# Masked cross-attention, then shared and top-2 routed experts, over eight batches

A Trainium2 kernel in raw Bass, and a series of changes to it. Each change is traced through the code, then its result is given.

The kernel normalises `X`, projects q, k and v through the PSUM bank `MIS`, and forms masked attention for 16 units of 8 heads, each handled as two groups of 4 heads. Queries and keys are split into bfloat16 parts, sent through DRAM into three `QK` slots, and used twice: `scores_max` finds row maxima in banks 0 and 1, and `attend` forms the scores with the maximum subtracted, exponentiates them into `E` and accumulates in bank `AVB`. `move` and `finish_unit` gather the result in `A`, scale it by reciprocal row sums and add it to `X`. A second part runs a shared expert and eight routed experts over four blocks of `X`. Each engine runs its own queue sorted by an emission time, and explicit semaphores order the engines against each other.

## The inputs

The reference program's inputs, by name, type and shape:

~~~text
x: float32 [8, 256, 512]
ctx_2048: float32 [8, 256, 512]
mask_Bx1x2048_fk1: float32 [8, 1, 512]
L0_xattn_Wq: float32 [256, 256]
L0_xattn_bq: float32 [256]
L0_xattn_Wk: float32 [256, 256]
L0_xattn_bk: float32 [256]
L0_xattn_Wv: float32 [256, 256]
L0_xattn_bv: float32 [256]
L0_ffn_router_w: float32 [8, 512]
L0_ffn_shared_gate: float32 [352, 512]
L0_ffn_shared_up: float32 [352, 512]
L0_ffn_shared_down: float32 [512, 352]
L0_ffn_w_gate: float32 [8, 352, 512]
L0_ffn_w_up: float32 [8, 352, 512]
L0_ffn_w_down: float32 [8, 512, 352]
~~~

## The kernel

This version passes the check below.

~~~python
import concourse.bass as bass
from concourse import mybir
from contextlib import ExitStack
F32 = mybir.dt.float32
BF = mybir.dt.bfloat16
U32 = mybir.dt.uint32
I32 = mybir.dt.int32
ALU = mybir.AluOpType
ACT = mybir.ActivationFunctionType
AX = mybir.AxisListType
B = 8
T = 512
NU = 16
NG = 32
NE = 8
NX = 105
NK = 108
QP = (0, 0, 1, 1, 0, 2)
KP = (0, 1, 0, 1, 2, 0)
SP = (0, .4, 2.0, 2.8)
STP = (.8, 1.2, 1.6, 2.4)
AVP = 3.2
IW = (128, 128, 96)
class Queue:
    def __init__(self):
        self.items = []
    def at(self, when, emit):
        self.items.append((when, len(self.items), emit))
    def run(self, eng):
        for _, _, emit in sorted(self.items, key=lambda x: x[:2]):
            emit(eng)
class Chain:
    def __init__(self, sem):
        self.sem, self.n = sem, 0
    def step(self, eng, ins):
        ins.then_inc(self.sem, 1)
        self.n += 1
        eng.wait_ge(self.sem, self.n)
def xattn_moe(nc, x, ctx, mask, maskc, wqkv, bqk, bv, sg, su, sd, wg, wu, wd, out):
    prt = nc.dram_tensor("scr_parts", (NU, 2, 128, 3, T), BF, kind="Internal").ap()
    auxq = nc.dram_tensor("scr_auxq", (B, 9, T), BF, kind="Internal").ap()
    auxk = nc.dram_tensor("scr_auxk", (B, 12, T), BF, kind="Internal").ap()
    sums = nc.dram_tensor("scr_sums", (NU, 8, T), F32, kind="Internal").ap()
    recs = nc.dram_tensor("scr_recs", (NU, 128, 32), F32, kind="Internal").ap()
    stack = ExitStack()
    with stack:
        def sb(name, shape, dt):
            return stack.enter_context(nc.sbuf_tensor(name, shape, dt))
        def sem(name):
            return stack.enter_context(nc.semaphore(name))
        X = sb("X", [128, 16, T], F32)
        ident = sb("ident", [128, 128], F32)
        identb = sb("identb", [128, 128], BF)
        SW = sb("SW", [128, 4384], F32)
        sgw = SW[:, 0:1440].rearrange("p (k i) -> p k i", k=4)
        suw = SW[:, 1440:2848].rearrange("p (k i) -> p k i", k=4)
        sdw = SW[:, 2848:4384].rearrange("p (k i) -> p k i", k=3)
        W0 = sb("W0", [128, 4352], BF)
        QK = sb("QK", [128, 3, 2, 8, T], BF)
        E = sb("E", [128, 4, 4, T], F32)
        VT = sb("VT", [128, 2, 4, 16, 32], F32)
        CT = sb("CT", [128, 2, 2, T], F32)
        XN = sb("XN", [128, 2, 2, T], F32)
        WQ = sb("WQ", [128, 3, 2, 256], F32)
        PT = sb("PT", [128, 2, 3, T], BF)
        FB = sb("FB", [128, 2, T], F32)
        T1 = sb("T1", [128, T], F32)
        MB = sb("MB", [128, 2, T], F32)
        U = sb("U", [128, 2, T], F32)
        A = sb("A", [128, T], F32)
        RB = sb("RB", [128, T], F32)
        bvB = sb("bvB", [128, 256], F32)
        bqkc = sb("bqkc", [128, 4], F32)
        smc = sb("smc", [128, 32], F32)
        TM = sb("TM", [128, B, 32], F32)
        zero = sb("zero", [128, 1], F32)
        mhalf = sb("mhalf", [128, 4], F32)
        MX = sb("MX", [128, 2, 16], F32)
        NR = sb("NR", [128, 16], F32)
        NMP = sb("NMP", [128, 2, 4, 12], BF)
        NT = sb("NT", [12, T], BF)
        SM = sb("SM", [128, 32], F32)
        RC = sb("RC", [128, 32], F32)
        ST6 = sb("ST6", [128, 4, 6], F32)
        MV = sb("MV", [128, 4, 2], F32)
        VE = sb("VE", [128, 4], F32)
        R0 = sb("R0", [128, 4], F32)
        RT = sb("RT", [128, 4], F32)
        RR = sb("RR", [128, 2, 4], F32)
        NMR = sb("NMR", [128, 2, 4], F32)
        iotai = sb("iotai", [128, 8], I32)
        iotaf = sb("iotaf", [128, 8], F32)
        LT = sb("LT", [128, 4, 8], F32)
        LE = sb("LE", [128, 4, 8], F32)
        LM = sb("LM", [128, 4], F32)
        LS = sb("LS", [128, 4], F32)
        M8 = sb("M8", [128, 4, 8], F32)
        IX = sb("IX", [128, 4, 8], U32)
        IF = sb("IF", [128, 4, 2], F32)
        C1 = sb("C1", [128, 4, 8], F32)
        CB = sb("CB", [128, 4, 8], F32)
        PS = stack.enter_context(nc.psum_tensor("PS", [128, 8, T], F32))
        AVB, MIS = 6, 7
        misb = PS[0:12, MIS, :].bitcast(BF)
        qkf = QK[:, :, :, :, :].rearrange("p a b c d -> p (a b c d)")
        ef = E[:, :, :, :].rearrange("p a b c -> p (a b c)")
        efb = ef.bitcast(BF)
        vtf = VT[:, :, :, :, :].rearrange("p a b c d -> p (a b c d)")
        WB = [W0[:, :]] + [qkf[:, 4352 * i:4352 * (i + 1)] for i in range(5)] \
            + [efb[:, 4352 * i:4352 * (i + 1)] for i in range(2)]
        wgw = [w[:, 0:1408].rearrange("p (k i) -> p k i", k=4) for w in WB]
        wuw = [w[:, 1408:2816].rearrange("p (k i) -> p k i", k=4) for w in WB]
        wdw = [w[:, 2816:4352].rearrange("p (k i) -> p k i", k=3) for w in WB]
        yT = [ef[:, 4352:6400].rearrange("p (k n) -> p k n", k=4),
              vtf[:, 0:2048].rearrange("p (k n) -> p k n", k=4)]
        yTb = [ef[:, 6400:7424].bitcast(BF).rearrange("p (k n) -> p k n", k=4),
               vtf[:, 2048:3072].bitcast(BF).rearrange("p (k n) -> p k n", k=4)]
        TH = vtf[:, 3072:4096].rearrange("p (a n) -> p a n", a=2)
        Y = [CT[:, :, :, :].rearrange("p a b n -> p (a b) n"), XN[:, :, :, :].rearrange("p a b n -> p (a b) n")]
        HS = WQ[:, :, :, :].rearrange("p a b n -> p a (b n)")
        HE = PT
        LG = NR
        LG = FB[0:8, 0, :]
        def qb(u):
            return (u % 3 - 1) % 3
        s = {n: sem(n) for n in (
            "w", "sw", "msk", "ax", "axw", "id", "vt1", "cst", "S", "mx", "nm", "nmt", "nmc", "ST", "ex", "av",
            "ave", "mm", "me", "qk", "vv", "vs", "fr", "pt", "sr", "rc", "rw", "rb", "a", "lnA", "lnP", "lnB", "xn",
            "dch", "pch", "ach", "gu", "te", "th", "h", "lg", "dn", "de", "ba", "y", "le", "rx", "out", "c1")}
        s_x = [sem(f"x{i}") for i in range(B)]
        s_ct = [sem(f"ct{i}") for i in range(2)]
        s_mb = [sem(f"mb{i}") for i in range(2)]
        s_pw = [sem(f"pw{i}") for i in range(2)]
        s_ld = [sem(f"ld{i}") for i in range(3)]
        s_nl = [sem(f"nl{i}") for i in range(2)]
        s_u = [sem(f"u{i}") for i in range(2)]
        s_we = [sem(f"we{i}") for i in range(NE)]
        pe, act, dve, pool, sp = (Queue() for _ in range(5))
        dch, pch = Chain(s["dch"]), Chain(s["pch"])
        uses = []
        for w in range(NU):
            uses += [(w - 3 + 8.6 / 32, ("q", w)), (w - 3 + 16.6 / 32, ("k", w)), (w - 2 + 28.6 / 32, ("v", w))]
        for g in range(NG):
            uses.append(((g // 2 - 1 + 24.5 / 32) if g % 2 == 0 else (g // 2 + 4.5 / 32), ("n", g)))
        uses.sort()
        mi = {name: i for i, (_, name) in enumerate(uses)}
        mt = {name: t for t, name in uses}
        def sp_setup(e):
            e.dma_start(X[:, 0:2, :], x[0].rearrange("(o p) t -> p o t", p=128)).then_inc(s_x[0], 16)
            e.dma_start(WQ[:, :, :, :], wqkv).then_inc(s["w"], 16)
            e.dma_start(bqkc[:, :], bqk).then_inc(s["w"], 16)
            e.dma_start(CT[:, 0, :, :], ctx[0].rearrange("(o p) t -> p o t", p=128)).then_inc(s_ct[0], 16)
            e.dma_start(MB[:, 0, :], mask[0:1, :].broadcast_to([128, T])).then_inc(s_mb[0], 16)
            e.dma_start(A[0:8, :], mask).then_inc(s["msk"], 16)
            e.dma_start(bvB[:, :], bv.broadcast_to([128, 256])).then_inc(s["cst"], 16)
            e.dma_start(smc[:, :], maskc).then_inc(s["cst"], 16)
            for b in range(1, B):
                e.dma_start(X[:, 2 * b:2 * b + 2, :],
                            x[b].rearrange("(o p) t -> p o t", p=128)).then_inc(s_x[b], 16)
                if b == 1:
                    e.dma_start(CT[:, 1, :, :], ctx[1].rearrange("(o p) t -> p o t", p=128)).then_inc(s_ct[1], 16)
                    e.dma_start(MB[:, 1, :], mask[1:2, :].broadcast_to([128, T])).then_inc(s_mb[1], 16)
                    e.wait_ge(s["ax"], 1)
                    e.dma_start(auxq.rearrange("b r t -> b (r t)"),
                                ef[0:8, 0:2304].bitcast(BF))\
                        .then_inc(s["axw"], 16)
                    e.dma_start(auxk.rearrange("b r t -> b (r t)"),
                                ef[0:8, 2304:5376].bitcast(BF))\
                        .then_inc(s["axw"], 16)
            m8 = mask.rearrange("b (c t) -> b c t", t=32)
            for b in range(B):
                e.dma_start(TM[:, b, :], m8[b:b + 1].broadcast_to([8, 16, 32])).then_inc(s["cst"], 16)
            e.dma_start(SW[:, 0:1440], sg).then_inc(s["sw"], 16)
            e.dma_start(SW[:, 1440:2848], su).then_inc(s["sw"], 16)
            e.dma_start(SW[:, 2848:4384], sd).then_inc(s["sw"], 16)
        sp.at(-20, sp_setup)
        def load_expert(i):
            def emit(e):
                e.dma_start(WB[i][:, 0:1408], wg[i]).then_inc(s_we[i], 16)
                e.dma_start(WB[i][:, 1408:2816], wu[i]).then_inc(s_we[i], 16)
                e.dma_start(WB[i][:, 2816:4352], wd[i]).then_inc(s_we[i], 16)
            return emit
        def pool_setup(e):
            e.memset(mhalf[:, :], -0.5)
            e.memset(zero[:, :], 0.0)
            e.memset(ident[:, :], 0.0).then_inc(s["id"], 1)
            e.wait_ge(s["id"], 1)
            e.affine_select(out=ident[:, :], in_=ident[:, :], compare_op=ALU.not_equal, fill=1.0, base=0,
                            pattern=[[-1, 128]], channel_multiplier=1).then_inc(s["id"], 1)
            e.memset(identb[:, :], 0.0).then_inc(s["id"], 1)
            e.wait_ge(s["id"], 3)
            e.affine_select(out=identb[:, :], in_=identb[:, :], compare_op=ALU.not_equal, fill=1.0, base=0,
                            pattern=[[-1, 128]], channel_multiplier=1).then_inc(s["id"], 1)
            e.iota(iotai[:, :], [[1, 8]], base=0, channel_multiplier=0).then_inc(s["id"], 1)
            e.wait_ge(s["id"], 5)
            e.tensor_copy(iotaf[:, :], iotai[:, :]).then_inc(s["id"], 1)
        pool.at(-20, pool_setup)
        def dve_setup(e):
            e.memset(VT[:, :, :, :, :], 1.0).then_inc(s["vt1"], 1)
        dve.at(-15, dve_setup)
        def dve_aux(e):
            e.wait_ge(s["msk"], 16)
            m = A[0:8, :]
            aq = ef[0:8, 0:2304].bitcast(BF)
            ak = ef[0:8, 2304:5376].bitcast(BF)
            a, c, r = (ef[0:8, 5376 + 512 * i:5888 + 512 * i] for i in range(3))
            def row(buf, i):
                return buf[:, i * T:(i + 1) * T]
            dch.step(e, e.tensor_scalar(a, m, -1.0, -1000.0, ALU.add, ALU.mult))
            dch.step(e, e.tensor_scalar(c, m, -1.0, 1000000.0, ALU.add, ALU.mult))
            for src, buf, places in ((a, aq, ((0,), (1,), (2,))), (m, aq, ((3, 4, 7), (5, 6), (8,))),
                                     (c, ak, ((3, 5, 8), (4, 6), (7,)))):
                for n, where in enumerate(places):
                    for i in where:
                        dch.step(e, e.tensor_copy(row(buf, i), src))
                    if n < 2:
                        dch.step(e, e.tensor_tensor(r, src, row(buf, where[0]), ALU.subtract))
                        src = r
            e.memset(ak[:, 0:3 * T], -1000.0)
            dch.step(e, e.memset(ak[:, 9 * T:12 * T], 1.0))
            e.memset(NR[0:1, 0:1], 0.0).then_inc(s["ax"], 1)
        dve.at(-10, dve_aux)
        def norm(n, tA, tP, tB, tN):
            k = 2 if n < 8 else 4
            x0 = 2 * n if n < 8 else 4 * (n - 8)
            def stage_a(e):
                if n < 8:
                    e.wait_ge(s_x[n], 16)
                else:
                    e.wait_ge(s["a"], 4 * (n - 7))
                if n:
                    e.wait_ge(s["lnB"], n)
                for i in range(k):
                    dch.step(e, e.bn_stats(ST6[:, i, :], X[:, x0 + i, :]))
                for i in range(k):
                    ins = e.bn_aggr(MV[:, i, :], ST6[:, i, :])
                dch.step(e, ins)
                e.tensor_scalar(VE[:, 0:k], MV[:, 0:k, 1], 1e-5, None, ALU.add).then_inc(s["lnA"], 1)
            def stage_p(e):
                e.wait_ge(s["lnA"], n + 1)
                if n:
                    e.wait_ge(s["lnB"], n)
                e.tensor_tensor(R0[:, 0:k], VE[:, 0:k], mhalf[:, 0:k], ALU.pow).then_inc(s["lnP"], 1)
            def stage_b(e):
                e.wait_ge(s["lnP"], n + 1)
                if n >= 2:
                    e.wait_ge(s["xn"], n - 1)
                r, t, rr = R0[:, 0:k], RT[:, 0:k], RR[:, n % 2, 0:k]
                dch.step(e, e.tensor_tensor(t, r, r, ALU.mult))
                dch.step(e, e.tensor_tensor(t, t, VE[:, 0:k], ALU.mult))
                dch.step(e, e.tensor_scalar(t, t, -0.5, 1.5, ALU.mult, ALU.add))
                dch.step(e, e.tensor_tensor(rr, r, t, ALU.mult))
                e.scalar_tensor_tensor(NMR[:, n % 2, 0:k], MV[:, 0:k, 0], -1.0, rr, ALU.mult, ALU.mult)\
                    .then_inc(s["lnB"], 1)
            def normalise(e):
                e.wait_ge(s["lnB"], n + 1)
                if n < 8:
                    if n >= 2:
                        e.wait_ge(s["mm"], mi["q", 2 * n - 3] + 1)
                    dst = XN[:, n % 2, :, :]
                else:
                    if n >= 10:
                        e.wait_ge(s["gu"], tuse[n - 10] + 1)
                        e.wait_ge(s["ba"], n - 9)
                    else:
                        e.wait_ge(s["mm"], len(uses))
                    dst = Y[n % 2]
                for i in range(k):
                    ins = e.activation(dst[:, i, :], X[:, x0 + i, :], ACT.Identity,
                                       bias=NMR[:, n % 2, i:i + 1], scale=RR[:, n % 2, i:i + 1])
                ins.then_inc(s["xn"], 1)
            dve.at(tA, stage_a)
            pool.at(tP, stage_p)
            dve.at(tB, stage_b)
            act.at(tN, normalise)
        def project_qk(w, i):
            b, o = w // 2, w % 2
            name = ("qk"[i], w)
            t0 = mt[name]
            def mm(kt):
                def emit(e):
                    if kt == 0:
                        e.wait_ge(s["me"], mi[name])
                        if i == 0:
                            e.wait_ge(s["xn"], b + 1)
                        else:
                            e.wait_ge(s_ct[b % 2], 16 * (b // 2 + 1))
                        if w == 0:
                            e.wait_ge(s["w"], 32)
                    src = XN[:, b % 2, kt, :] if i == 0 else CT[:, b % 2, kt, :]
                    ins = e.matmul(PS[:, MIS, :], WQ[:, i, kt, 128 * o:128 * o + 128], src,
                                   start=(kt == 0), stop=(kt == 1))
                    if kt == 1:
                        ins.then_inc(s["mm"], 1)
                return emit
            pe.at(t0, mm(0))
            pe.at(t0 + 4 / 32, mm(1))
            def evac(e):
                e.wait_ge(s["mm"], mi[name] + 1)
                if w:
                    e.wait_ge(s["fr"], 2 * w - 1 + i)
                if w == 0 and i == 0:
                    e.wait_ge(s["w"], 32)
                    e.activation(bqkc[:, 0:2], bqkc[:, 0:2], ACT.Copy, scale=0.25).then_inc(s["c1"], 1)
                    e.wait_ge(s["c1"], 1)
                e.activation(FB[:, i, :], PS[:, MIS, :], ACT.Identity, bias=bqkc[:, 2 * i + o:2 * i + o + 1],
                             scale=1.0 if i else 0.25)\
                    .then_inc(s["me"], 1)
            act.at(t0 + 5.2 / 32, evac)
            def split(e):
                e.wait_ge(s["me"], mi[name] + 1)
                e.wait_ge(s_mb[b % 2], 16 * (b // 2 + 1))
                if w == 0 and i == 0:
                    e.wait_ge(s["id"], 6)
                if 2 * w + i:
                    e.wait_ge(s["pt"], 2 * w + i)
                e.tensor_tensor(T1[:, :], FB[:, i, :], MB[:, b % 2, :], ALU.mult).then_inc(s["fr"], 1)
                e.wait_ge(s["fr"], 2 * w + i + 1)
                if w:
                    e.wait_ge(s_pw[i], 16 * w)
                z = zero[:, 0:1].broadcast_to([128, T])
                pch.step(e, e.tensor_tensor(PT[:, i, 0, :], T1[:, :], z, ALU.add))
                pch.step(e, e.tensor_tensor(T1[:, :], T1[:, :], PT[:, i, 0, :], ALU.subtract))
                pch.step(e, e.tensor_tensor(PT[:, i, 1, :], T1[:, :], z, ALU.add))
                e.tensor_tensor(PT[:, i, 2, :], T1[:, :], PT[:, i, 1, :], ALU.subtract).then_inc(s["pt"], 1)
            pool.at(t0 + 5.5 / 32, split)
            def write(e):
                e.wait_ge(s["pt"], 2 * w + i + 1)
                e.dma_start(prt[w, i], PT[:, i, :, :]).then_inc(s_pw[i], 16)
            sp.at(t0 + 15 / 32, write)
        def load_unit(w):
            b = w // 2
            def emit(e):
                e.wait_ge(s_pw[0], 16 * (w + 1))
                e.wait_ge(s_pw[1], 16 * (w + 1))
                if w >= 3:
                    e.wait_ge(s["ST"], 16 * (w - 2))
                if w == 0:
                    e.wait_ge(s["axw"], 32)
                done = s_ld[w % 3]
                for i, parts in ((0, QP), (1, KP)):
                    dst = QK[:, qb(w), i, :, :]
                    src = prt[w, i].rearrange("(h d) r t -> r d h t", d=16)
                    for j in range(6):
                        e.dma_start(dst[16 * j:16 * j + 16], src[parts[j]]).then_inc(done, 16)
                e.dma_start(QK[96:105, qb(w), 0, :, :],
                            auxq[b].rearrange("r (o t) -> r o t", o=1).broadcast_to([9, 8, T])).then_inc(done, 16)
                e.dma_start(QK[96:108, qb(w), 1, :, :],
                            auxk[b].rearrange("r (o t) -> r o t", o=1).broadcast_to([12, 8, T])).then_inc(done, 16)
            sp.at(w - 2 + 1 / 32, emit)
        def project_v(w):
            b, half = w // 2, w % 2
            name = ("v", w)
            t0 = mt[name]
            def mm(j):
                def emit(e):
                    if j == 0:
                        e.wait_ge(s["me"], mi[name])
                        e.wait_ge(s_ct[b % 2], 16 * (b // 2 + 1))
                    st = 2 * half + j
                    for kt in range(2):
                        ins = e.matmul(PS[:, MIS, 256 * j:256 * j + 256], CT[:, b % 2, kt, 128 * st:128 * st + 128],
                                       WQ[:, 2, kt, :], start=(kt == 0), stop=(kt == 1))
                    if j == 1:
                        ins.then_inc(s["mm"], 1)
                return emit
            pe.at(t0, mm(0))
            pe.at(t0 + 4 / 32, mm(1))
            def evac(e):
                e.wait_ge(s["mm"], mi[name] + 1)
                if w == 0:
                    e.wait_ge(s["cst"], 32 + 16 * B)
                    e.wait_ge(s["vt1"], 1)
                if b >= 2:
                    e.wait_ge(s["av"], 16 * (b - 1))
                for j in range(2):
                    ins = e.tensor_tensor(VT[:, b % 2, 2 * half + j, :, 0:16],
                                          PS[:, MIS, 256 * j:256 * j + 256].rearrange("p (h d) -> p h d", d=16),
                                          bvB[:, :].rearrange("p (h d) -> p h d", d=16), ALU.add)
                    if j == 0:
                        ins.then_inc(s["vv"], 1)
                ins.then_inc(s["me"], 1)
            dve.at(t0 + 5.2 / 32, evac)
            def scale(e):
                e.wait_ge(s["vv"], w + 1)
                e.wait_ge(s["me"], mi[name] + 1)
                for j in range(2):
                    st = 2 * half + j
                    v = VT[:, b % 2, st, :, 0:16]
                    m = smc[:, 4 * b + st:4 * b + st + 1].rearrange("p (a c) -> p a c", a=1).broadcast_to([128, 16, 16])
                    ins = e.tensor_tensor(v, v, m, ALU.mult)
                    ins.then_inc(s["vs"], 1)
            pool.at(t0 + 5.5 / 32, scale)
        def load_ctx(b):
            def emit(e):
                e.wait_ge(s["mm"], mi["v", 2 * b - 3] + 1)
                e.dma_start(CT[:, b % 2, :, :], ctx[b].rearrange("(o p) t -> p o t", p=128)).then_inc(s_ct[b % 2], 16)
                e.wait_ge(s["fr"], 4 * b - 4)
                e.dma_start(MB[:, b % 2, :], mask[b:b + 1, :].broadcast_to([128, T])).then_inc(s_mb[b % 2], 16)
            sp.at(mt["v", 2 * b - 3] + 4 / 32, emit)
        def scores_max(g):
            u, h0 = g // 2, 4 * (g % 2)
            t0 = g / 2 - 1
            for n in range(16):
                hh, tt = n // 4, n % 4
                N = 16 * g + n
                def mm(e, hh=hh, tt=tt, n=n, N=N):
                    if n == 0 and g % 2 == 0:
                        e.wait_ge(s_ld[u % 3], 14 * 16 * (u // 3 + 1))
                    if N >= 2:
                        e.wait_ge(s["mx"], N - 1)
                    e.matmul(PS[:, N % 2, :], QK[0:NX, qb(u), 0, h0 + hh, 128 * tt:128 * tt + 128],
                             QK[0:NX, qb(u), 1, h0 + hh, :], start=True, stop=True).then_inc(s["S"], 1)
                def mx(e, hh=hh, tt=tt, n=n, N=N):
                    e.wait_ge(s["S"], N + 1)
                    e.tensor_reduce(MX[:, g % 2, 4 * tt + hh:4 * tt + hh + 1], PS[:, N % 2, :], AX.X, ALU.max)\
                        .then_inc(s["mx"], 1)
                pe.at(t0 + (n - n % 4 + SP[n % 4]) / 32, mm)
                dve.at(t0 + (n + .9) / 32, mx)
            def split(e):
                e.wait_ge(s["mx"], 16 * (g + 1))
                if g:
                    e.wait_ge(s["nm"], g)
                else:
                    e.wait_ge(s["ax"], 1)
                if g >= 2:
                    e.wait_ge(s["mm"], mi["n", g - 2] + 1)
                p = NMP[:, g % 2, :, :]
                r = NR[:, :].rearrange("p (t h) -> p t h", t=4)
                dch.step(e, e.tensor_scalar(NR[:, :], MX[:, g % 2, :], -1.0, None, ALU.mult))
                dch.step(e, e.tensor_copy(p[:, :, 0:4], r))
                dch.step(e, e.tensor_tensor(r, r, p[:, :, 0:4], ALU.subtract))
                dch.step(e, e.tensor_copy(p[:, :, 4:8], r))
                e.tensor_tensor(p[:, :, 8:12], r, p[:, :, 4:8], ALU.subtract).then_inc(s["nm"], 1)
            dve.at(t0 + 16.5 / 32, split)
            def turn(e):
                e.wait_ge(s["me"], mi["n", g])
                e.wait_ge(s["nm"], g + 1)
                if g == 0:
                    e.wait_ge(s["id"], 4)
                for tt in range(4):
                    ins = e.transpose(misb[:, 128 * tt:128 * tt + 128], NMP[:, g % 2, tt, :], identb[:, :])
                ins.then_inc(s["mm"], 1)
            pe.at(mt["n", g], turn)
            def evac(e):
                e.wait_ge(s["mm"], mi["n", g] + 1)
                if g:
                    e.wait_ge(s_nl[(g - 1) % 2], 16 * ((g - 1) // 2 + 1))
                e.activation(NT[:, :], misb[:, 0:T], ACT.Copy).then_inc(s["me"], 1)
                e.wait_ge(s["me"], mi["n", g] + 1)
                e.wait_ge(s_ld[u % 3], 14 * 16 * (u // 3 + 1))
                e.dma_start(QK[NX:NK, qb(u), 0, h0:h0 + 4, :], NT[:, :]).then_inc(s_nl[g % 2], 16)
            act.at(mt["n", g] + 1.2 / 32, evac)
        def attend(g):
            u, h0, b = g // 2, 4 * (g % 2), g // 4
            t0 = g / 2
            for st in range(4):
                for hh in range(4):
                    k = 16 * g + 4 * st + hh
                    xi = k // 2
                    def mm(e, st=st, hh=hh, k=k, xi=xi):
                        if st == 0 and hh == 0:
                            e.wait_ge(s_nl[g % 2], 16 * (g // 2 + 1))
                        if k % 2 == 0 and xi >= 2:
                            e.wait_ge(s["ex"], xi - 1)
                        ins = e.matmul(PS[:, 2 + 2 * (xi % 2) + k % 2, :],
                                       QK[0:NK, qb(u), 1, h0 + hh, 128 * st:128 * st + 128],
                                       QK[0:NK, qb(u), 0, h0 + hh, :], start=True, stop=True)
                        if k % 2 == 1:
                            ins.then_inc(s["ST"], 1)
                    pe.at(t0 + (4 * st + STP[hh]) / 32, mm)
                for j in range(2):
                    xi = 8 * g + 2 * st + j
                    def ex(e, st=st, j=j, xi=xi):
                        e.wait_ge(s["ST"], xi + 1)
                        if 4 * g + st >= 4:
                            e.wait_ge(s["av"], 4 * g + st - 3)
                        elif xi == 0:
                            e.wait_ge(s["axw"], 32)
                        bank = 2 + 2 * (xi % 2)
                        e.activation(E[:, st, 2 * j:2 * j + 2, :], PS[:, bank:bank + 2, :], ACT.Exp)\
                            .then_inc(s["ex"], 1)
                    act.at(t0 + (4 * st + 2 * j + 2) / 32, ex)
                def av(e, st=st):
                    e.wait_ge(s["ex"], 2 * (4 * g + st) + 2)
                    if st == 0:
                        if g:
                            e.wait_ge(s["ave"], g)
                        if g % 4 == 0:
                            e.wait_ge(s["vs"], 4 * (b + 1))
                    for hh in range(4):
                        ins = e.matmul(PS[32 * hh:32 * hh + 32, AVB, :],
                                       VT[:, b % 2, st, 4 * (g % 4) + hh, :], E[:, st, hh, :],
                                       start=(st == 0), stop=(st == 3))
                    ins.then_inc(s["av"], 1)
                pe.at(t0 + (4 * st + 4 + AVP) / 32, av)
            def evac(e):
                e.wait_ge(s["av"], 4 * g + 4)
                if g >= 2:
                    e.wait_ge(s_u[g % 2], 80 * (g // 2))
                e.activation(U[:, g % 2, :], PS[:, AVB, :], ACT.Copy).then_inc(s["ave"], 1)
            act.at(t0 + 20.2 / 32, evac)
            def move(e):
                e.wait_ge(s["ave"], g + 1)
                if g % 2 == 0 and u:
                    e.wait_ge(s["a"], u)
                if u == 0 and g == 0:
                    e.wait_ge(s["ax"], 1)
                for hh in range(4):
                    r = 64 * (g % 2) + 16 * hh
                    e.dma_start(A[r:r + 16, :], U[32 * hh:32 * hh + 16, g % 2, :]).then_inc(s_u[g % 2], 16)
                e.dma_start(sums[u, h0:h0 + 4], U[16:128:32, g % 2, :]).then_inc(s_u[g % 2], 16)
            sp.at(t0 + 21.5 / 32, move)
        def finish_unit(u):
            b, o = u // 2, u % 2
            t0 = u + 1 + 6 / 32
            def read(e):
                e.wait_ge(s_u[0], 80 * (u + 1))
                e.wait_ge(s_u[1], 80 * (u + 1))
                if u:
                    e.wait_ge(s["rc"], u)
                e.dma_start(SM[:, :], sums[u].rearrange("h (c t) -> (h c) t", t=32)).then_inc(s["sr"], 16)
            sp.at(t0 + 3 / 32, read)
            def recip(e):
                e.wait_ge(s["sr"], 16 * (u + 1))
                if u:
                    e.wait_ge(s["rw"], 16 * u)
                if u == 0:
                    e.wait_ge(s["cst"], 32 + 16 * B)
                dch.step(e, e.reciprocal(RC[:, :], SM[:, :]))
                e.tensor_tensor(RC[:, :], RC[:, :], TM[:, b, :], ALU.mult).then_inc(s["rc"], 1)
            dve.at(t0 + 8 / 32, recip)
            def spread(e):
                e.wait_ge(s["rc"], u + 1)
                e.dma_start(recs[u], RC[:, :]).then_inc(s["rw"], 16)
                e.wait_ge(s["rw"], 16 * (u + 1))
                if u:
                    e.wait_ge(s["a"], u)
                e.dma_start(RB[:, :], recs[u].rearrange("(h o c) t -> h o (c t)", o=1, c=16)
                            .broadcast_to([8, 16, T])).then_inc(s["rb"], 16)
            sp.at(t0 + 9.5 / 32, spread)
            def add(e):
                e.wait_ge(s["rb"], 16 * (u + 1))
                e.wait_ge(s_u[0], 80 * (u + 1))
                e.wait_ge(s_u[1], 80 * (u + 1))
                e.wait_ge(s["xn"], b + 1)
                pch.step(e, e.tensor_tensor(RB[:, :], A[:, :], RB[:, :], ALU.mult))
                e.tensor_tensor(X[:, u, :], X[:, u, :], RB[:, :], ALU.add).then_inc(s["a"], 1)
            pool.at(t0 + 16 / 32, add)
        norm(0, -12, -12, -11, -11)
        for b in range(1, B):
            norm(b, 2 * b - 5 + .70, 2 * b - 5 + .75, 2 * b - 4 + .31, 2 * b - 4 + .40)
        for w in range(NU):
            project_qk(w, 0)
            project_qk(w, 1)
            project_v(w)
            load_unit(w)
        for b in range(2, B):
            load_ctx(b)
        for g in range(NG):
            scores_max(g)
            attend(g)
        for u in range(NU):
            finish_unit(u)
        pool.at(-2, load_expert(0))
        guq, der = [], []
        seq = []
        def T_(blk, j):
            seq.append(("T", blk, j))
        def G_(blk, z, it):
            seq.append(("G", blk, z, it))
        def D_(blk, z, nt):
            seq.append(("D", blk, z, nt))
        for blk in range(4):
            if blk == 0:
                T_(0, 0)
                T_(0, 1)
                for it in range(3):
                    G_(0, 0, it)
            seq.append(("R", blk))
            D_(blk, 0, 0)
            G_(blk, 1, 0)
            D_(blk, 0, 1)
            G_(blk, 1, 1)
            D_(blk, 0, 2)
            G_(blk, 1, 2)
            D_(blk, 0, 3)
            for z in range(1, 9):
                if z < 8:
                    nxt = [(blk, z + 1, i) for i in range(3)]
                else:
                    nxt = [(blk + 1, 0, i) for i in range(3)] if blk < 3 else []
                if z == 7 and blk < 3:
                    T_(blk + 1, 0)
                    T_(blk + 1, 1)
                for nt in range(4):
                    if nt < len(nxt):
                        G_(*nxt[nt])
                    D_(blk, z, nt)
        guq = [q for q in seq if q[0] in "TG"]
        gi = {q: i for i, q in enumerate(guq)}
        tq = {q: i for i, q in enumerate([q for q in guq if q[0] == "T"])}
        hq = {q: i for i, q in enumerate([q for q in guq if q[0] == "G"])}
        dq = {q: i for i, q in enumerate([q for q in seq if q[0] in "RD"])}
        tuse = {blk: gi["T", blk, 1] for blk in range(4)}
        def wait_pair(e, q):
            i = gi[q] - 2
            if i < 0:
                return
            p = guq[i]
            if p[0] == "T":
                e.wait_ge(s["te"], tq[p] + 1)
            else:
                e.wait_ge(s["h"], hq[p] + 1)
        base = 17.0
        dt_ = 1 / 32
        for n, item in enumerate(seq):
            t0 = base + n * dt_
            if item[0] == "T":
                _, blk, j = item
                pair = 2 * (gi[item] % 2)
                def f(e, blk=blk, j=j, pair=pair, item=item):
                    if blk == 0 and j == 0:
                        e.wait_ge(s["mx"], 16 * NG)
                        e.wait_ge(s["ex"], 8 * NG)
                        e.wait_ge(s["ave"], NG)
                        e.wait_ge(s["me"], len(uses))
                    wait_pair(e, item)
                    e.wait_ge(s["xn"], 8 + blk + 1)
                    for k in (2 * j, 2 * j + 1):
                        for nt in range(4):
                            ins = e.transpose(PS[:, pair + k % 2, 128 * nt:128 * nt + 128],
                                              Y[blk % 2][:, nt, 128 * k:128 * k + 128], ident[:, :])
                    ins.then_inc(s["gu"], 1)
                pe.at(t0, f)
                def f(e, blk=blk, j=j, pair=pair, item=item):
                    e.wait_ge(s["gu"], gi[item] + 1)
                    if blk == 0 and j == 0:
                        e.wait_ge(s["av"], 4 * NG)
                    if blk >= 2:
                        e.wait_ge(s["gu"], gi["G", blk - 2, 8, 2] + 1)
                    e.activation(yT[blk % 2][:, 2 * j:2 * j + 2, :], PS[:, pair:pair + 2, :], ACT.Copy)
                    e.activation(yTb[blk % 2][:, 2 * j:2 * j + 2, :], PS[:, pair:pair + 2, :], ACT.Copy)\
                        .then_inc(s["te"], 1)
                act.at(t0 + .5 * dt_, f)
            elif item[0] == "G":
                _, blk, z, it = item
                pair = 2 * (gi[item] % 2)
                w = IW[it]
                def f(e, blk=blk, z=z, it=it, pair=pair, w=w, item=item):
                    wait_pair(e, item)
                    if z == 0:
                        e.wait_ge(s["te"], 2 * (blk + 1))
                        if blk == 0:
                            e.wait_ge(s["sw"], 48)
                        wg_, wu_, y = sgw, suw, yT[blk % 2]
                    else:
                        if blk == 0 and it == 0:
                            e.wait_ge(s_we[z - 1], 48)
                        wg_, wu_, y = wgw[z - 1], wuw[z - 1], yTb[blk % 2]
                    wg2 = w + 8 if z == 0 and it == 2 else w
                    for k in range(4):
                        e.matmul(PS[0:wg2, pair, :], wg_[:, k, 128 * it:128 * it + wg2], y[:, k, :],
                                 start=(k == 0), stop=(k == 3))
                    for k in range(4):
                        ins = e.matmul(PS[0:w, pair + 1, :], wu_[:, k, 128 * it:128 * it + w], y[:, k, :],
                                       start=(k == 0), stop=(k == 3))
                    ins.then_inc(s["gu"], 1)
                pe.at(t0, f)
                def f(e, blk=blk, z=z, it=it, pair=pair, w=w, item=item):
                    e.wait_ge(s["gu"], gi[item] + 1)
                    if hq[item] >= 2:
                        e.wait_ge(s["h"], hq[item] - 1)
                    e.activation(TH[0:w, hq[item] % 2, :], PS[0:w, pair, :], ACT.Tanh, scale=0.5)\
                        .then_inc(s["th"], 1)
                    if z == 0 and it == 2:
                        if blk:
                            e.wait_ge(s["dn"], dq["R", blk - 1] + 1)
                        e.activation(LG, PS[96:104, pair, :], ACT.Copy).then_inc(s["lg"], 1)
                act.at(t0 + .5 * dt_, f)
                def f(e, blk=blk, z=z, it=it, pair=pair, w=w, item=item):
                    e.wait_ge(s["th"], hq[item] + 1)
                    if z == 0:
                        if blk:
                            e.wait_ge(s["dn"], dq["D", blk - 1, 0, 3] + 1)
                        elif it == 0:
                            e.wait_ge(s["mm"], len(uses))
                        if it == 2:
                            e.wait_ge(s["lg"], blk + 1)
                        dst = HS[0:w, it, :]
                    else:
                        prev = ("D", blk, z - 2, 3) if z >= 3 else (("D", blk - 1, 6 + z, 3) if blk else None)
                        if prev:
                            e.wait_ge(s["dn"], dq[prev] + 1)
                        else:
                            e.wait_ge(s_pw[0], 16 * NU)
                            e.wait_ge(s_pw[1], 16 * NU)
                        dst = HE[0:w, z % 2, it, :]
                    e.scalar_tensor_tensor(dst, TH[0:w, hq[item] % 2, :], 1.0, PS[0:w, pair + 1, :],
                                           ALU.add, ALU.mult).then_inc(s["h"], 1)
                dve.at(t0 + .7 * dt_, f)
            elif item[0] == "R":
                blk = item[1]
                r = dq[item]
                bank = 4 + r % 4
                def f(e, blk=blk, r=r, bank=bank):
                    e.wait_ge(s["lg"], blk + 1)
                    if r >= 4:
                        e.wait_ge(s["de"], r - 3)
                    for nt in range(4):
                        ins = e.transpose(PS[:, bank, 8 * nt:8 * nt + 8], LG[:, 128 * nt:128 * nt + 128],
                                          ident[0:8, 0:8])
                    ins.then_inc(s["dn"], 1)
                pe.at(t0, f)
                def f(e, blk=blk, r=r, bank=bank):
                    e.wait_ge(s["dn"], r + 1)
                    if blk:
                        e.wait_ge(s["de"], r)
                    e.tensor_copy(LT[:, :, :], PS[:, bank, 0:32].rearrange("p (a b) -> p a b", a=4))\
                        .then_inc(s["de"], 1)
                    e.wait_ge(s["de"], r + 1)
                    def bc(ap):
                        return ap.rearrange("p (a o) -> p a o", o=1).broadcast_to([128, 4, 8])
                    dch.step(e, e.tensor_reduce(LM[:, :], LT[:, :, :], AX.X, ALU.max))
                    e.tensor_tensor(LE[:, :, :], LT[:, :, :], bc(LM[:, :]), ALU.subtract).then_inc(s["le"], 1)
                    e.wait_ge(s["rx"], blk + 1)
                    dch.step(e, e.tensor_reduce(LS[:, :], LE[:, :, :], AX.X, ALU.add))
                    dch.step(e, e.reciprocal(LS[:, :], LS[:, :]))
                    dch.step(e, e.tensor_tensor(LE[:, :, :], LE[:, :, :], bc(LS[:, :]), ALU.mult))
                    for nt in range(4):
                        ins = e.max(M8[:, nt, :], LE[:, nt, :])
                    dch.step(e, ins)
                    for nt in range(4):
                        ins = e.max_index(IX[:, nt, :], M8[:, nt, :], LE[:, nt, :])
                    dch.step(e, ins)
                    dch.step(e, e.tensor_copy(IF[:, :, :], IX[:, :, 0:2]))
                    io = iotaf[:, :].rearrange("p (o a) -> p o a", o=1).broadcast_to([128, 4, 8])
                    dch.step(e, e.tensor_tensor(C1[:, :, :], io, bc(IF[:, :, 0]), ALU.is_equal))
                    dch.step(e, e.tensor_tensor(C1[:, :, :], C1[:, :, :], bc(M8[:, :, 0]), ALU.mult))
                    dch.step(e, e.tensor_tensor(CB[:, :, :], io, bc(IF[:, :, 1]), ALU.is_equal))
                    dch.step(e, e.tensor_tensor(CB[:, :, :], CB[:, :, :], bc(M8[:, :, 1]), ALU.mult))
                    dch.step(e, e.tensor_tensor(CB[:, :, :], CB[:, :, :], C1[:, :, :], ALU.add))
                    dch.step(e, e.tensor_scalar(CB[:, :, :], CB[:, :, :], 0.5, None, ALU.mult))
                dve.at(t0 + .7 * dt_, f)
                def f(e, blk=blk):
                    e.wait_ge(s["le"], blk + 1)
                    e.activation(LE[:, :, :], LE[:, :, :], ACT.Exp).then_inc(s["rx"], 1)
                act.at(t0 + .8 * dt_, f)
            else:
                _, blk, z, nt = item
                r = dq[item]
                bank = 4 + r % 4
                def f(e, blk=blk, z=z, nt=nt, r=r, bank=bank):
                    if nt == 0:
                        e.wait_ge(s["h"], hq["G", blk, z, 2] + 1)
                    if r >= 4:
                        e.wait_ge(s["de"], r - 3)
                    for it in range(3):
                        w = IW[it]
                        if z == 0:
                            ins = e.matmul(PS[:, bank, :], HS[0:w, it, 128 * nt:128 * nt + 128], sdw[0:w, it, :],
                                           start=(it == 0), stop=(it == 2))
                        else:
                            ins = e.matmul(PS[:, bank, :], HE[0:w, z % 2, it, 128 * nt:128 * nt + 128],
                                           wdw[z - 1][0:w, it, :], start=(it == 0), stop=(it == 2))
                    ins.then_inc(s["dn"], 1)
                pe.at(t0, f)
                def f(e, blk=blk, z=z, nt=nt, r=r, bank=bank):
                    e.wait_ge(s["dn"], r + 1)
                    acc = X[:, 4 * blk + nt, :]
                    if z == 0:
                        e.wait_ge(s["ba"], blk + 1)
                        ins = e.scalar_tensor_tensor(acc, PS[:, bank, :], 0.5, acc, ALU.mult, ALU.add)
                    else:
                        e.wait_ge(s["de"], dq["D", blk, z - 1, nt] + 1)
                        ins = e.scalar_tensor_tensor(acc, PS[:, bank, :], CB[:, nt, z - 1:z], acc,
                                                     ALU.mult, ALU.add)
                    ins.then_inc(s["de"], 1)
                dve.at(t0 + .7 * dt_, f)
                if z == 8:
                    def f(e, blk=blk, nt=nt, r=r):
                        e.wait_ge(s["de"], r + 1)
                        t = 4 * blk + nt
                        e.dma_start(out[t // 2, 128 * (t % 2):128 * (t % 2) + 128, :], X[:, t, :])\
                            .then_inc(s["out"], 16)
                    sp.at(t0 + .9 * dt_, f)
        def when(item):
            return base + seq.index(item) * dt_
        def add_base(blk):
            def f(e):
                e.wait_ge(s["xn"], 8 + blk + 1)
                for nt in range(4):
                    ins = e.tensor_tensor(X[:, 4 * blk + nt, :], X[:, 4 * blk + nt, :], Y[blk % 2][:, nt, :], ALU.add)
                ins.then_inc(s["ba"], 1)
            return f
        def late_expert(i):
            def f(e):
                if i <= 5:
                    e.wait_ge(s["ST"], 16 * (14 if i == 1 else 15 if i <= 3 else 16))
                else:
                    e.wait_ge(s["av"], 4 * NG)
                load_expert(i)(e)
            return f
        norm(8, 15.50, 15.55, 15.75, 15.80)
        norm(9, 15.90, 15.92, 16.05, 16.06)
        pool.at(15.85, add_base(0))
        pool.at(16.07, add_base(1))
        norm(10, when(("D", 0, 4, 0)) + .2 * dt_, when(("D", 0, 4, 1)), when(("D", 0, 5, 0)) + .2 * dt_,
             when(("D", 0, 5, 1)) + .2 * dt_)
        pool.at(when(("D", 0, 5, 2)), add_base(2))
        norm(11, when(("D", 1, 4, 0)) + .2 * dt_, when(("D", 1, 4, 1)), when(("D", 1, 5, 0)) + .2 * dt_,
             when(("D", 1, 5, 1)) + .2 * dt_)
        pool.at(when(("D", 1, 5, 2)), add_base(3))
        pool.at(15.3, late_expert(1))
        pool.at(16.08, late_expert(2))
        pool.at(16.09, late_expert(3))
        for i in range(4, 8):
            pool.at(16.1 + i / 100, late_expert(i))
        sp.at(1000, lambda e: e.wait_ge(s["out"], 16 * 16))
        block = stack.enter_context(nc.Block())
        @block.sync
        def _(eng):
            sp.run(eng)
        @block.tensor
        def _(eng):
            pe.run(eng)
        @block.scalar
        def _(eng):
            act.run(eng)
        @block.vector
        def _(eng):
            dve.run(eng)
        @block.gpsimd
        def _(eng):
            pool.run(eng)
def kernel(**inputs):
    import numpy as np
    import concourse.bacc as bacc
    from concourse.bass_utils import run_bass_kernel_spmd as run
    a = {k: np.asarray(v) for k, v in inputs.items()}
    c = np.ascontiguousarray
    p = "L0_xattn_"
    f = "L0_ffn_"
    def rows(w):
        return c(w.T.reshape(-1, 128, w.shape[0]).transpose(1, 0, 2))
    def down(w):
        t = np.zeros((384, w.shape[0]), w.dtype)
        t[:352] = w.T
        return t.reshape(3, 128, w.shape[0]).transpose(1, 0, 2).reshape(128, -1)
    mask = a["mask_Bx1x2048_fk1"].reshape(8, 512)
    arrays = {
        "x": c(a["x"]),
        "ctx": c(a["ctx_2048"]),
        "mask": c(mask),
        "maskc": c(mask.reshape(32, 128).T),
        "wqkv": c(np.stack([rows(a[p + n]) for n in ("Wq", "Wk", "Wv")], axis=1)),
        "bqk": c(np.concatenate([a[p + "bq"].reshape(2, 128).T, a[p + "bk"].reshape(2, 128).T], axis=1)),
        "bv": c(a[p + "bv"].reshape(1, 256)),
        "sg": c(rows(np.concatenate([a[f + "shared_gate"], a[f + "router_w"]], axis=0)).reshape(128, -1)),
        "su": c(rows(a[f + "shared_up"]).reshape(128, -1)),
        "sd": c(down(a[f + "shared_down"])),
        "wg": c(np.stack([rows(w).reshape(128, -1) for w in a[f + "w_gate"]])),
        "wu": c(np.stack([rows(w).reshape(128, -1) for w in a[f + "w_up"]])),
        "wd": c(np.stack([down(w) for w in a[f + "w_down"]])),
    }
    nc = bacc.Bacc("TRN2", target_bir_lowering=False, num_devices=1)
    args = {n: nc.dram_tensor(f"in_{n}", v.shape, mybir.dt.from_np(v.dtype), kind="ExternalInput").ap()
            for n, v in arrays.items()}
    out = nc.dram_tensor("out_0", (8, 256, 512), F32, kind="ExternalOutput").ap()
    xattn_moe(nc, out=out, **args)
    r = run(nc, [{f"in_{n}": v for n, v in arrays.items()}], core_ids=[0])
    return r.results[0]["out_0"]
~~~

## The check

Each version is built for the chip and then run in the instruction-level simulator with its race detector on. The run must end, and the outputs must be finite and agree with the reference within bounds. A version can fail by a data race (a PSUM bank conflict among them), a semaphore race, a deadlock, NaN or inf, wrong values, a read of memory that it has not written, or a refusal by the build. The simulator fills memory that was never written with NaN and refuses most reads of bytes that still belong to an earlier tile.

## Change 1, to the kernel above

~~~diff
--- before.py
+++ after.py
@@ -502,8 +502,8 @@
             act.at(t0 + 20.2 / 32, evac)
             def move(e):
                 e.wait_ge(s["ave"], g + 1)
-                if g % 2 == 0 and u:
-                    e.wait_ge(s["a"], u)
+                if g % 2 == 0 and u >= 2:
+                    e.wait_ge(s["a"], u - 1)
                 if u == 0 and g == 0:
                     e.wait_ge(s["ax"], 1)
                 for hh in range(4):
~~~

The change lets move start the first half of a unit's copies into A once s["a"] has reached u - 1, where it waited for u, and drops that wait for u = 1. Two things are to be checked: whether add of unit u - 1 has finished reading A before move writes unit u into it, and whether the odd-g move, which has no wait on s["a"], is ordered after that read.

`A` is one `[128, T]` buffer. `add` reads all 128 rows in `pch.step(e, e.tensor_tensor(RB[:, :], A[:, :], RB[:, :], ALU.mult))` and raises `s["a"]` by one when it ends, so a count of u covers the reads of units 0 to u - 1. For u = 1 the move of g = 2 now waits only for `s["ave"]` to reach 3. It stands on sp at 1 + 21.5/32, behind `spread` of unit 0, which ends by issuing the load of `RB`. `add` of unit 0 stands on pool at 1 + 22/32 and waits for that load. `s["ave"]` is raised by act's copy of `AVB` into `U`, which needs nothing from that `add`. The DMA can write `A` while gpsimd still reads it.

The odd move writes rows 64 to 127 and has no wait on `s["a"]` of its own. For g = 3, at 1.5 + 21.5/32, none lies before it on sp, but the `write` of `("k", 4)` does, at 1 + 31.6/32. Its `pt` count comes from the `split` at 1 + 22.1/32, behind that `add` on pool, so the move of g = 3 follows the read. The even move at 1 + 21.5/32 stands in front of that `write`. Unit 1's first write into `A` is already unordered with unit 0's product.

Verdict: it fails with a data race.

Result: the version failed with a data race.

~~~text
RaceCondition: Single-core race (core 0)
WRITE(A) without proper synchronization with prior op READ(A) which is Pool instruction #71, but this WRITE is only synchronized with Pool instructions through #63. The current op is SDMA packets on HWDGE queue of SP (qSPDynamicHW) engines 0,1,2,3,4,5,6,7,8,9,10,11,12,13,14,15 (#109 on engine 0).
Prior Instruction I-9984 :  PL TensorTensor wait:S[xn]>=1 out=[dt.float32@RB_set:[[512, 128], [1, 512]]] in=[dt.float32@A_set:[[512, 128], [1, 512]], dt.float32@RB_set:[[512, 128], [1, 512]]] op=AluOpType.mult  update:S[pch]++1
Current Instruction I-190 :  SP DMACopy wait:S[ave]>=3 out=[dt.float32@A_set:[[512, 16], [1, 512]]] in=[dt.float32@U_set:[[1024, 16], [1, 512]]] queue=qSPDynamicHW mode=Copy oob_is_err=True cce_op=AluOpType.bypass single_packet=False ant_dge_precooked=False  update:S[u0]+=16
~~~

## Change 2, to the kernel above

~~~diff
--- before.py
+++ after.py
@@ -17,9 +17,6 @@
 NK = 108
 QP = (0, 0, 1, 1, 0, 2)
 KP = (0, 1, 0, 1, 2, 0)
-SP = (0, .4, 2.0, 2.8)
-STP = (.8, 1.2, 1.6, 2.4)
-AVP = 3.2
 IW = (128, 128, 96)
 class Queue:
     def __init__(self):
@@ -294,7 +291,7 @@
                         ins.then_inc(s["mm"], 1)
                 return emit
             pe.at(t0, mm(0))
-            pe.at(t0 + 4 / 32, mm(1))
+            pe.at(t0 + 1 / 32, mm(1))
             def evac(e):
                 e.wait_ge(s["mm"], mi[name] + 1)
                 if w:
@@ -306,7 +303,7 @@
                 e.activation(FB[:, i, :], PS[:, MIS, :], ACT.Identity, bias=bqkc[:, 2 * i + o:2 * i + o + 1],
                              scale=1.0 if i else 0.25)\
                     .then_inc(s["me"], 1)
-            act.at(t0 + 5.2 / 32, evac)
+            act.at(t0 + 2.5 / 32, evac)
             def split(e):
                 e.wait_ge(s["me"], mi[name] + 1)
                 e.wait_ge(s_mb[b % 2], 16 * (b // 2 + 1))
@@ -323,11 +320,11 @@
                 pch.step(e, e.tensor_tensor(T1[:, :], T1[:, :], PT[:, i, 0, :], ALU.subtract))
                 pch.step(e, e.tensor_tensor(PT[:, i, 1, :], T1[:, :], z, ALU.add))
                 e.tensor_tensor(PT[:, i, 2, :], T1[:, :], PT[:, i, 1, :], ALU.subtract).then_inc(s["pt"], 1)
-            pool.at(t0 + 5.5 / 32, split)
+            pool.at(t0 + 3.5 / 32, split)
             def write(e):
                 e.wait_ge(s["pt"], 2 * w + i + 1)
                 e.dma_start(prt[w, i], PT[:, i, :, :]).then_inc(s_pw[i], 16)
-            sp.at(t0 + 15 / 32, write)
+            sp.at(t0 + 11 / 32, write)
         def load_unit(w):
             b = w // 2
             def emit(e):
@@ -365,7 +362,7 @@
                         ins.then_inc(s["mm"], 1)
                 return emit
             pe.at(t0, mm(0))
-            pe.at(t0 + 4 / 32, mm(1))
+            pe.at(t0 + 1 / 32, mm(1))
             def evac(e):
                 e.wait_ge(s["mm"], mi[name] + 1)
                 if w == 0:
@@ -380,7 +377,7 @@
                     if j == 0:
                         ins.then_inc(s["vv"], 1)
                 ins.then_inc(s["me"], 1)
-            dve.at(t0 + 5.2 / 32, evac)
+            dve.at(t0 + 2.5 / 32, evac)
             def scale(e):
                 e.wait_ge(s["vv"], w + 1)
                 e.wait_ge(s["me"], mi[name] + 1)
@@ -390,7 +387,7 @@
                     m = smc[:, 4 * b + st:4 * b + st + 1].rearrange("p (a c) -> p a c", a=1).broadcast_to([128, 16, 16])
                     ins = e.tensor_tensor(v, v, m, ALU.mult)
                     ins.then_inc(s["vs"], 1)
-            pool.at(t0 + 5.5 / 32, scale)
+            pool.at(t0 + 4 / 32, scale)
         def load_ctx(b):
             def emit(e):
                 e.wait_ge(s["mm"], mi["v", 2 * b - 3] + 1)
@@ -415,7 +412,7 @@
                     e.wait_ge(s["S"], N + 1)
                     e.tensor_reduce(MX[:, g % 2, 4 * tt + hh:4 * tt + hh + 1], PS[:, N % 2, :], AX.X, ALU.max)\
                         .then_inc(s["mx"], 1)
-                pe.at(t0 + (n - n % 4 + SP[n % 4]) / 32, mm)
+                pe.at(t0 + n / 32, mm)
                 dve.at(t0 + (n + .9) / 32, mx)
             def split(e):
                 e.wait_ge(s["mx"], 16 * (g + 1))
@@ -447,10 +444,11 @@
                 if g:
                     e.wait_ge(s_nl[(g - 1) % 2], 16 * ((g - 1) // 2 + 1))
                 e.activation(NT[:, :], misb[:, 0:T], ACT.Copy).then_inc(s["me"], 1)
+            act.at(mt["n", g] + 1.2 / 32, evac)
+            def place(e):
                 e.wait_ge(s["me"], mi["n", g] + 1)
-                e.wait_ge(s_ld[u % 3], 14 * 16 * (u // 3 + 1))
                 e.dma_start(QK[NX:NK, qb(u), 0, h0:h0 + 4, :], NT[:, :]).then_inc(s_nl[g % 2], 16)
-            act.at(mt["n", g] + 1.2 / 32, evac)
+            sp.at(mt["n", g] + 2.2 / 32, place)
         def attend(g):
             u, h0, b = g // 2, 4 * (g % 2), g // 4
             t0 = g / 2
@@ -468,7 +466,7 @@
                                        QK[0:NK, qb(u), 0, h0 + hh, :], start=True, stop=True)
                         if k % 2 == 1:
                             ins.then_inc(s["ST"], 1)
-                    pe.at(t0 + (4 * st + STP[hh]) / 32, mm)
+                    pe.at(t0 + (4 * st + hh + .3) / 32, mm)
                 for j in range(2):
                     xi = 8 * g + 2 * st + j
                     def ex(e, st=st, j=j, xi=xi):
@@ -493,7 +491,7 @@
                                        VT[:, b % 2, st, 4 * (g % 4) + hh, :], E[:, st, hh, :],
                                        start=(st == 0), stop=(st == 3))
                     ins.then_inc(s["av"], 1)
-                pe.at(t0 + (4 * st + 4 + AVP) / 32, av)
+                pe.at(t0 + (4 * st + 6.6) / 32, av)
             def evac(e):
                 e.wait_ge(s["av"], 4 * g + 4)
                 if g >= 2:
~~~

The change moves many emission times in the queues, and takes the copy of NT into QK off the act queue into place on the sp queue, without its s_ld wait. Two things are to be checked: whether place writes rows NX:NK of a QK slot only after attend of the slot's earlier unit has read them, and whether every wait in the reordered queues can be met by work not queued behind it.

Slot `qb(u)` last served unit u - 3. `load_unit` of u stands on sp at u - 2 + 1/32 and waits for `s["ST"]` to reach 16 * (u - 2). At 16 increments per unit that is the end of unit u - 3's `attend` matmuls, which complete in program order by the TensorE page of the Trainium skill. `place` stands behind that wait, at u - 1 + 26.7/32 for even g and u + 6.7/32 for odd g. `load_unit` writes query rows 0 to 104 and `place` rows 105 to 107, so the dropped `s_ld` wait protected no shared row.

In 32nds of a unit, the uses of `MIS` start at 4.5, 8.6, 16.6, 24.5 and 28.6 and are emptied at 5.7, 11.1, 19.1, 25.7 and 31.1, each before the next. Score n needs the `mx` emitted at n - 1.1, and `av` at 4 * st + 6.6 needs the `ex` at 4 * st + 4. After setup, one wait of the attention part looks forward: `move` at 21.5 needs `add` at 22. Pool's work before that, up to `split` at 20.1, needs of sp only earlier work, so no circle closes.

Verdict: it passes the check.

Result: the version passed the check.

## Change 3, to the kernel above

~~~diff
--- before.py
+++ after.py
@@ -67,7 +67,7 @@
         T1 = sb("T1", [128, T], F32)
         MB = sb("MB", [128, 2, T], F32)
         U = sb("U", [128, 2, T], F32)
-        A = sb("A", [128, T], F32)
+        A = sb("A", [128, 2, T], F32)
         RB = sb("RB", [128, T], F32)
         bvB = sb("bvB", [128, 256], F32)
         bqkc = sb("bqkc", [128, 4], F32)
@@ -151,7 +151,7 @@
             e.dma_start(bqkc[:, :], bqk).then_inc(s["w"], 16)
             e.dma_start(CT[:, 0, :, :], ctx[0].rearrange("(o p) t -> p o t", p=128)).then_inc(s_ct[0], 16)
             e.dma_start(MB[:, 0, :], mask[0:1, :].broadcast_to([128, T])).then_inc(s_mb[0], 16)
-            e.dma_start(A[0:8, :], mask).then_inc(s["msk"], 16)
+            e.dma_start(A[0:8, 0, :], mask).then_inc(s["msk"], 16)
             e.dma_start(bvB[:, :], bv.broadcast_to([128, 256])).then_inc(s["cst"], 16)
             e.dma_start(smc[:, :], maskc).then_inc(s["cst"], 16)
             for b in range(1, B):
@@ -200,7 +200,7 @@
         dve.at(-15, dve_setup)
         def dve_aux(e):
             e.wait_ge(s["msk"], 16)
-            m = A[0:8, :]
+            m = A[0:8, 0, :]
             aq = ef[0:8, 0:2304].bitcast(BF)
             ak = ef[0:8, 2304:5376].bitcast(BF)
             a, c, r = (ef[0:8, 5376 + 512 * i:5888 + 512 * i] for i in range(3))
@@ -502,13 +502,13 @@
             act.at(t0 + 20.2 / 32, evac)
             def move(e):
                 e.wait_ge(s["ave"], g + 1)
-                if g % 2 == 0 and u:
-                    e.wait_ge(s["a"], u)
+                if g % 2 == 0 and u >= 2:
+                    e.wait_ge(s["a"], u - 1)
                 if u == 0 and g == 0:
                     e.wait_ge(s["ax"], 1)
                 for hh in range(4):
                     r = 64 * (g % 2) + 16 * hh
-                    e.dma_start(A[r:r + 16, :], U[32 * hh:32 * hh + 16, g % 2, :]).then_inc(s_u[g % 2], 16)
+                    e.dma_start(A[r:r + 16, u % 2, :], U[32 * hh:32 * hh + 16, g % 2, :]).then_inc(s_u[g % 2], 16)
                 e.dma_start(sums[u, h0:h0 + 4], U[16:128:32, g % 2, :]).then_inc(s_u[g % 2], 16)
             sp.at(t0 + 21.5 / 32, move)
         def finish_unit(u):
@@ -529,7 +529,7 @@
                     e.wait_ge(s["cst"], 32 + 16 * B)
                 dch.step(e, e.reciprocal(RC[:, :], SM[:, :]))
                 e.tensor_tensor(RC[:, :], RC[:, :], TM[:, b, :], ALU.mult).then_inc(s["rc"], 1)
-            dve.at(t0 + 8 / 32, recip)
+            dve.at(t0 + 14.9 / 32, recip)
             def spread(e):
                 e.wait_ge(s["rc"], u + 1)
                 e.dma_start(recs[u], RC[:, :]).then_inc(s["rw"], 16)
@@ -538,15 +538,15 @@
                     e.wait_ge(s["a"], u)
                 e.dma_start(RB[:, :], recs[u].rearrange("(h o c) t -> h o (c t)", o=1, c=16)
                             .broadcast_to([8, 16, T])).then_inc(s["rb"], 16)
-            sp.at(t0 + 9.5 / 32, spread)
+            sp.at(t0 + 16.5 / 32, spread)
             def add(e):
                 e.wait_ge(s["rb"], 16 * (u + 1))
                 e.wait_ge(s_u[0], 80 * (u + 1))
                 e.wait_ge(s_u[1], 80 * (u + 1))
                 e.wait_ge(s["xn"], b + 1)
-                pch.step(e, e.tensor_tensor(RB[:, :], A[:, :], RB[:, :], ALU.mult))
+                pch.step(e, e.tensor_tensor(RB[:, :], A[:, u % 2, :], RB[:, :], ALU.mult))
                 e.tensor_tensor(X[:, u, :], X[:, u, :], RB[:, :], ALU.add).then_inc(s["a"], 1)
-            pool.at(t0 + 16 / 32, add)
+            pool.at(t0 + 24 / 32, add)
         norm(0, -12, -12, -11, -11)
         for b in range(1, B):
             norm(b, 2 * b - 5 + .70, 2 * b - 5 + .75, 2 * b - 4 + .31, 2 * b - 4 + .40)
~~~

The change gives A two halves picked by u % 2, loosens the s["a"] wait in move by one unit, and emits recip, spread and add later. Two things are to be checked: whether the larger A fits in SBUF and add has read each half before move rewrites it, and whether every wait in the shifted queues is met by work not queued behind it.

The `sb` calls sum to 212,244 bytes per partition with `A` at 4,096, under the about 208 KiB that the SBUF page of the Trainium skill gives as usable. Half u % 2 was last read by `add` of unit u - 2. `s["a"]` rises once per `add`, so `e.wait_ge(s["a"], u - 1)` covers units 0 to u - 2, and the odd move follows the even one on sp. For u = 0 the mask in half 0 is covered by the `s["ax"]` wait; half 1 is untouched before u = 1.

In 32nds after time u, unit u - 1 has `read` at 9, `recip` at 20.9, `spread` at 22.5 and `add` at 30, each needing the one before. `move` of unit u, at 21.5, stands in front of that `spread`, but of pool it needs only `add` of unit u - 2, at 30 of the period before; `spread` needs the same older `add`. At the end, `add` of unit 14 at 15.94 precedes the expert loads from 16.08 on, which wait on PE counts alone. Every wait in these five is met by work emitted before it.

Verdict: it passes the check.

Result: the version passed the check.

## Change 4, on top of change 2

~~~diff
--- before.py
+++ after.py
@@ -136,9 +136,14 @@
         dch, pch = Chain(s["dch"]), Chain(s["pch"])
         uses = []
         for w in range(NU):
-            uses += [(w - 3 + 8.6 / 32, ("q", w)), (w - 3 + 16.6 / 32, ("k", w)), (w - 2 + 28.6 / 32, ("v", w))]
+            uses += [(w - 3 + 4 / 32, ("q", w)), (w - 3 + 9 / 32, ("k", w)), (w - 2 + 14 / 32, ("v", w))]
         for g in range(NG):
-            uses.append(((g // 2 - 1 + 24.5 / 32) if g % 2 == 0 else (g // 2 + 4.5 / 32), ("n", g)))
+            uses.append(((g - 1) / 2 - 1 + (21.2 if g % 2 == 0 else 2.2 + 16) / 32 + (0 if g % 2 == 0 else 0), ("n", g)))
+        uses = []
+        for w in range(NU):
+            uses += [(w - 3 + 4 / 32, ("q", w)), (w - 3 + 9 / 32, ("k", w)), (w - 2 + 14 / 32, ("v", w))]
+        for g in range(NG):
+            uses.append(((g // 2 - 1 + 21 / 32) if g % 2 == 0 else (g // 2 + 2 / 32), ("n", g)))
         uses.sort()
         mi = {name: i for i, (_, name) in enumerate(uses)}
         mt = {name: t for t, name in uses}
@@ -226,7 +231,7 @@
                 else:
                     e.wait_ge(s["a"], 4 * (n - 7))
                 if n:
-                    e.wait_ge(s["lnB"], n)
+                    e.wait_ge(s["lnP"], n)
                 for i in range(k):
                     dch.step(e, e.bn_stats(ST6[:, i, :], X[:, x0 + i, :]))
                 for i in range(k):
@@ -309,8 +314,6 @@
                 e.wait_ge(s_mb[b % 2], 16 * (b // 2 + 1))
                 if w == 0 and i == 0:
                     e.wait_ge(s["id"], 6)
-                if 2 * w + i:
-                    e.wait_ge(s["pt"], 2 * w + i)
                 e.tensor_tensor(T1[:, :], FB[:, i, :], MB[:, b % 2, :], ALU.mult).then_inc(s["fr"], 1)
                 e.wait_ge(s["fr"], 2 * w + i + 1)
                 if w:
@@ -416,12 +419,8 @@
                 dve.at(t0 + (n + .9) / 32, mx)
             def split(e):
                 e.wait_ge(s["mx"], 16 * (g + 1))
-                if g:
-                    e.wait_ge(s["nm"], g)
-                else:
-                    e.wait_ge(s["ax"], 1)
                 if g >= 2:
-                    e.wait_ge(s["mm"], mi["n", g - 2] + 1)
+                    e.wait_ge(s["nmt"], g - 1)
                 p = NMP[:, g % 2, :, :]
                 r = NR[:, :].rearrange("p (t h) -> p t h", t=4)
                 dch.step(e, e.tensor_scalar(NR[:, :], MX[:, g % 2, :], -1.0, None, ALU.mult))
@@ -437,10 +436,10 @@
                     e.wait_ge(s["id"], 4)
                 for tt in range(4):
                     ins = e.transpose(misb[:, 128 * tt:128 * tt + 128], NMP[:, g % 2, tt, :], identb[:, :])
-                ins.then_inc(s["mm"], 1)
+                ins.then_inc(s["nmt"], 1)
             pe.at(mt["n", g], turn)
             def evac(e):
-                e.wait_ge(s["mm"], mi["n", g] + 1)
+                e.wait_ge(s["nmt"], g + 1)
                 if g:
                     e.wait_ge(s_nl[(g - 1) % 2], 16 * ((g - 1) // 2 + 1))
                 e.activation(NT[:, :], misb[:, 0:T], ACT.Copy).then_inc(s["me"], 1)
@@ -485,6 +484,7 @@
                         if g:
                             e.wait_ge(s["ave"], g)
                         if g % 4 == 0:
+                            e.wait_ge(s["vs"], 8 * b + 4 * 1)
                             e.wait_ge(s["vs"], 4 * (b + 1))
                     for hh in range(4):
                         ins = e.matmul(PS[32 * hh:32 * hh + 32, AVB, :],
~~~

The change retimes uses, makes stage_a wait on lnP instead of lnB, drops waits in both split functions, moves turn's increment from mm to nmt, and adds a vs wait in av. Two things are to be checked: whether mm still reaches the counts that waits take from mi and len(uses), and whether vs can reach 8 * b + 4 before PE's av needs it.

`turn` now raises `nmt`, yet `uses` still holds 32 n entries among 80, so `mm` can reach only 48. `evac` of `("q", 3)`, index 10, asks for 11 when nine increments exist, and stops act at 6.5/32. `vs` rises 4 per batch; with b = 1 the new wait asks for 12, while the matmuls of `("v", 4)` and `("v", 5)` stand behind that `av` on PE, leaving 8. Both counts are out of reach, at emission times above 0.

`T1` is met far earlier. Pool emits `split` of `("q", 0)` at -3 + 7.5/32 and of `("k", 0)` at -3 + 12.5/32. The first ends by reading `T1` into `PT[:, i, 2, :]` and raising `pt`; its `pch` waits cover only the three operations before. With the `pt` wait gone, the second waits on `me` and `s_mb`, raised by act and a DMA, then writes `T1`. No semaphore orders that write after the read. By the GPSIMD page of the Trainium skill a Q7 core finishes its share, here the same partitions, before its next instruction, so the chip would not be harmed; the race detector still demands the order.

Verdict: it fails with a data race.

Result: the version failed with a data race.

~~~text
RaceCondition: Single-core race (core 0)
WRITE(T1) without proper synchronization with prior op READ(T1) which is Pool instruction #19, but this WRITE is only synchronized with Pool instructions through #18.
Prior Instruction I-9800 :  PL TensorTensor wait:S[pch]>=3 out=[dt.bfloat16@PT_set+1024:[[3072, 128], [1, 512]]] in=[dt.float32@T1_set:[[512, 128], [1, 512]], dt.bfloat16@PT_set+512:[[3072, 128], [1, 512]]] op=AluOpType.subtract  update:S[pt]++1
Current Instruction I-9803 :  PL TensorTensor wait:S[mb0]>=16 out=[dt.float32@T1_set:[[512, 128], [1, 512]]] in=[dt.float32@FB_set+512:[[1024, 128], [1, 512]], dt.float32@MB_set:[[1024, 128], [1, 512]]] op=AluOpType.mult  update:S[fr]++1
~~~

## Change 5, on top of change 2

~~~diff
--- before.py
+++ after.py
@@ -17,6 +17,9 @@
 NK = 108
 QP = (0, 0, 1, 1, 0, 2)
 KP = (0, 1, 0, 1, 2, 0)
+SP = (0, .4, 2.0, 2.8)
+STP = (.8, 1.2, 1.6, 2.4)
+AVP = 3.2
 IW = (128, 128, 96)
 class Queue:
     def __init__(self):
@@ -136,9 +139,14 @@
         dch, pch = Chain(s["dch"]), Chain(s["pch"])
         uses = []
         for w in range(NU):
-            uses += [(w - 3 + 8.6 / 32, ("q", w)), (w - 3 + 16.6 / 32, ("k", w)), (w - 2 + 28.6 / 32, ("v", w))]
+            uses += [(w - 3 + 4 / 32, ("q", w)), (w - 3 + 9 / 32, ("k", w)), (w - 2 + 14 / 32, ("v", w))]
         for g in range(NG):
-            uses.append(((g // 2 - 1 + 24.5 / 32) if g % 2 == 0 else (g // 2 + 4.5 / 32), ("n", g)))
+            uses.append(((g - 1) / 2 - 1 + (21.2 if g % 2 == 0 else 2.2 + 16) / 32 + (0 if g % 2 == 0 else 0), ("n", g)))
+        uses = []
+        for w in range(NU):
+            uses += [(w - 3 + 4 / 32, ("q", w)), (w - 3 + 9 / 32, ("k", w)), (w - 2 + 14 / 32, ("v", w))]
+        for g in range(NG):
+            uses.append(((g // 2 - 1 + 21 / 32) if g % 2 == 0 else (g // 2 + 2 / 32), ("n", g)))
         uses.sort()
         mi = {name: i for i, (_, name) in enumerate(uses)}
         mt = {name: t for t, name in uses}
~~~

The change restores the constants SP, STP and AVP, which no emission uses, and gives the q, k, v and n entries of uses new times, building the list twice and keeping the second. Two things are to be checked: whether the new order of uses of bank MIS leaves every mm and me wait reachable in the queues, and whether the earlier evac of project_v writes VT only after av has read that half.

`mi` and `mt` are built from the second `uses` alone. In 32nds of a unit, `MIS` is used on PE at 2 (odd n), 4 (q), 9 (k), 14 (v) and 21 (even n), and emptied on act or dve at 3.2, 6.5, 11.5, 16.5 and 22.2. Each use waits for `me` to reach its index, the evacuation of the use before, and each of these times lies ahead of the next start; 22.2 precedes the odd n at 34. `mm` rises with a use's last matmul, at most 1/32 after its first and before its `evac`. `turn` also needs dve's `split` at 16.5 or 0.5, ahead of 21 or 2.

The `VT` half of batch b was last read by `av` of g = 4b - 5. `av` rises 4 per group, so 4b - 4 groups make the 16 * (b - 1) for which `evac` waits, and PE's matmuls complete in program order. That last `av` stands at 2b - 2 + 2.6/32, the first `evac` of batch b at 2b - 2 + 16.5/32. The write therefore follows every read, and its wait is met by earlier work.

Verdict: it passes the check.

Result: the version passed the check.
